# A change to a kernel

A Trainium2 kernel in raw Bass. Each change is traced through the code before it is run; then its result is given, and at the end why.

## The inputs

From the reference program:

~~~python
kernel_name = 'mk_vit_tower_d1_tok_img768_r4_b7b4ca'
~~~

The reference program's inputs, by name, type and shape:

~~~text
x: float32 [16, 3, 96, 96]
L0_tok_W: float32 [192, 768]
L0_tok_b: float32 [192]
L0_attn_w_in: float32 [192, 768]
L0_attn_b_in: float32 [768]
L0_attn_w_filt: float32 [64, 192]
L0_attn_b_filt: float32 [192]
L0_attn_w_short: float32 [192, 1, 3]
L0_attn_b_short: float32 [192]
L0_attn_w_out: float32 [192, 192]
L0_attn_b_out: float32 [192]
L0_ffn_router_w: float32 [192, 8]
L0_ffn_router_b: float32 [8]
L0_ffn_w1: float32 [8, 192, 288]
L0_ffn_b1: float32 [8, 288]
L0_ffn_w2: float32 [8, 288, 192]
L0_ffn_b2: float32 [8, 192]
~~~

## The kernel

This version passes the check below. Parts that the changes do not touch are left out, as marked.

~~~python
import math
import concourse.bass as bass
from concourse import mybir
from contextlib import ExitStack
D = 192
DA, DB = 128, 64
IMAGES, SEQ = 16, 36
TOK = IMAGES * SEQ
TT = [(s, min(128, TOK - s)) for s in range(0, TOK, 128)]
NT = len(TT)
PIX = 768
KP = PIX // 128
PAIRS = IMAGES // 2
PTOK = 2 * SEQ
POINTS = 54
PF = 2 * POINTS
HALF = TOK // 2
HIM = IMAGES // 2
TAPS = 64
E = 8
HID = 288
HC = E * HID // 128
GATE_COL = [(192, 128), (320, 128), (448, 128), (576, 128), (704, 64)]
P_BZA, P_BZB, P_BV1A, P_BV2A, P_BV2B, P_WSA, P_WSB, P_BSA, P_BSB, P_B1 = 0, 1, 2, 3, 4, 5, 8, 11, 12, 13
NPAR = P_B1 + HC
CHUNKS = [(0, 1), (2, 3, 4)]
EPS = 1e-5
LN2_STEP = 6
PIECES = 6
W1P = HC * 128 // PIECES
W2P = HC // PIECES
WARM = 11
RING = 5
G_LAG, DOWN_LAG = 1, 4
ROWS128 = dict(ident=128, tokb=D, par=NPAR, iota=E, rb=E, rw=2 * E)
ROWS65 = dict(waug=D, basis=2 * PF)
ROWS108 = dict(fwd=PF, inv=2 * PTOK)
# ... lines 38 to 44 left out
def build(nc, xt, tokw, win, binx, rows128, rows65, rows108, late128, b2, w1, w2, c_sel, out):
    f32, f32r, u32 = mybir.dt.float32, mybir.dt.float32r, mybir.dt.uint32
    ALU, ACT, AX = mybir.AluOpType, mybir.ActivationFunctionType, mybir.AxisListType
    ctx = ExitStack()
    with ctx:
        def sb(name, shape, dt=f32):
            return ctx.enter_context(nc.sbuf_tensor(name, shape, dt))
        def sem(name):
            return ctx.enter_context(nc.semaphore(name))
        x_s = sb("x_s", [128, KP * TOK])
        tokw_s = sb("tokw_s", [128, KP, D])
        win_s = sb("win_s", [128, 2, 4 * D])
        win_h = sb("win_h", [128, 2, 4 * D], f32r)
        win_l = sb("win_l", [128, 2, 4 * D], f32r)
# ... lines 59 to 63 left out
        ident_s, tokb_s, par_s, iota_s, rb_s = (pk128[:, at[n]] for n in ("ident", "tokb", "par", "iota", "rb"))
# ... lines 65 to 82 left out
        b2_l = sb("b2_l", [2 * E, D], f32r)
        sel_r = sb("sel_r", [2 * E, HC * 128], f32r)
        eps_s = sb("eps_s", [128, 1])
        minus_half = sb("minus_half", [128, 1])
        euler = sb("euler", [128, E * len(CHUNKS[-1])])
        idle = sb("idle", [128, 512], mybir.dt.bfloat16)
        h_s = sb("h_s", [128, NT, D])
# ... lines 90 to 93 left out
        mv = [sb(f"mv{n}", [128, NT, 2]) for n in range(2)]
        sd = [sb(f"sd{n}", [128, NT]) for n in range(2)]
        rs = [sb(f"rs{n}", [128, NT]) for n in range(2)]
        xn = [sb("xn", [128, NT, 2 * DA])] * 2
        xt32 = [sb("xt32", [128, 2, TOK])] * 2
        xth = [sb("xth", [128, 2, TOK], f32r)] * 2
        xtl = [sb("xtl", [128, TOK], f32r)] * 2
        spec_s = sb("spec_s", [PF, 2, D])
        xp_s = win_s[:PTOK + 1, :, :].rearrange("p a n -> p (a n)").rearrange("p (g d) -> p g d", d=D)
        p_s = [x_s[:PF, n * PAIRS * D:(n + 1) * PAIRS * D].rearrange("p (g d) -> p g d", d=D) for n in range(2)]
# ... lines 104 to 108 left out
        xs_a = sb("xs_a", [DA, TOK])
        xs_b = sb("xs_b", [DB, TOK])
# ... lines 111 to 127 left out
        CW = max(sum(TT[t][1] for t in ts) for ts in CHUNKS)
# ... lines 129 to 131 left out
        bank = [ctx.enter_context(nc.psum_tensor(f"bank{i}", [128, 512], f32)) for i in range(8)]
# ... lines 133 to 136 left out
        tok_done, spec_mm, tr_done, px_done, fwd_done, gate_mm, inv_done, wo_done = map(
            sem, ["tok_done", "spec_mm", "tr_done", "px_done", "fwd_done", "gate_mm", "inv_done", "wo_done"])
        tr2_done, rt_done, gtr_done, up_done, gb_done, down_done, acc_done = map(
            sem, ["tr2_done", "rt_done", "gtr_done", "up_done", "gb_done", "down_done", "acc_done"])
        win_hi, w1_hi, w2_hi, sm_hi, win_lo, w1_lo, w2_lo, sm_lo = map(
            sem, ["win_hi", "w1_hi", "w2_hi", "sm_hi", "win_lo", "w1_lo", "w2_lo", "sm_lo"])
        idle_set, powers_set = sem("idle_set"), sem("powers_set")
        eps_set, lg_set, spec_ev, h_ready, hb_ready, h2_ready = map(
            sem, ["eps_set", "lg_set", "spec_ev", "h_ready", "hb_ready", "h2_ready"])
        stat, var_ready, sd_ready, rs_ready, xn_ready, xt_ready, hi_ready, split = (
            [sem(f"{n}{k}") for k in (1, 2)] for n in
            ("stat", "var_ready", "sd_ready", "rs_ready", "xn_ready", "xt_ready", "hi_ready", "split"))
        px_ev, spec_mul, silu_done, gate_done, xs_mid, xs_step, y_done, yt_done = map(
            sem, ["px_ev", "spec_mul", "silu_done", "gate_done", "xs_mid", "xs_step", "y_done", "yt_done"])
        lg_ev, mx_ready, dl_ready, ix_ready, best, exp_done, sum_ready, ghl_ready, gT_ready = map(
# ... lines 152 to 155 left out
        NS = len(steps)
# ... lines 157 to 160 left out
            return stage[:, q, :].rearrange("p (a n) -> p a n", a=2)
        def piece2(q):
            return stage[:, q, :W2P * D].rearrange("p (j d) -> p j d", d=D)
        def tile_of(token):
            return token // 128
        block = ctx.enter_context(nc.Block())
        @block.sync
        def _(sp):
            def load_x(t):
                s, n = TT[t]
                sp.dma_start(x_s[:, KP * s:KP * (s + n)], xt[:, KP * s:KP * (s + n)]).then_inc(ld_x[t], 16)
            load_x(0)
            load_x(1)
            load_x(2)
            sp.dma_start(win_s[:, :, :], win).then_inc(ld_win, 16)
            load_x(3)
            load_x(4)
            for q in range(PIECES):
                sp.dma_start(stage[:, q, :], w1[:, q, :]).then_inc(ld_w1[q], 16)
            sp.wait_ge(win_lo, 2)
            sp.dma_start(xp_s[PTOK:PTOK + 1, :, :], binx.partition_broadcast(PAIRS).rearrange("(o g) d -> o g d", o=1)).then_inc(ld_binx, 16)
            for q in range(PIECES):
                sp.wait_ge(w1_lo, q + 1)
                sp.dma_start(stage[:, q, :W2P * D], w2[:, q, :]).then_inc(ld_w2[q], 16)
            for t, (s, n) in enumerate(TT):
                sp.wait_ge(fin_done, t + 1)
                sp.dma_start(out[s:s + n, :], o_s[:n, t, :]).then_inc(stored, 16)
            sp.wait_ge(stored, 16 * NT)
        @block.gpsimd
        def _(pool):
# ... lines 191 to 196 left out
            def low_w1(q):
                pool.wait_ge(w1_hi, q + 1)
                c = slice(q * W1P, (q + 1) * W1P)
                g.tensor_tensor(w1_l[:, :, c], piece1(q), w1_h[:, :, c].bitcast(f32), ALU.subtract).then_inc(w1_lo, 1)
            def low_w2(q):
                pool.wait_ge(w2_hi, q + 1)
                c = slice(q * W2P, (q + 1) * W2P)
                g.tensor_tensor(w2_l[:, c, :], piece2(q), w2_h[:, c, :].bitcast(f32), ALU.subtract).then_inc(w2_lo, 1)
            def with_bias(t):
                rows = TT[t][1]
                pool.wait_ge(h_ready, t + 1)
                g.tensor_tensor(hb_s[:rows, t, :], h_s[:rows, t, :], bout_s[:rows, :], ALU.add).then_inc(hb_ready, 1)
            pool.wait_ge(sm_hi, 2)
            g.tensor_tensor(rw_l[:, :, :], rw_s, rw_h[:, :, :].bitcast(f32), ALU.subtract).then_inc(sm_lo, 1)
            g.tensor_tensor(b2_l[:, :], b2_s[:, :], b2_h[:, :].bitcast(f32), ALU.subtract).then_inc(sm_lo, 1)
            for q in range(PIECES):
                low_w1(q)
            pool.wait_ge(ld_late, 16)
            with_bias(0)
            with_bias(1)
            def inverse_deviation(t):
                rows = TT[t][1]
                pool.wait_ge(var_ready[1], 2 * t + 2)
                g.tensor_tensor(rs[1][:rows, t:t + 1], mv[1][:rows, t, 1:2], minus_half[:rows, :], ALU.pow).then_inc(rs_ready[1], 1)
            def exponentials(c):
                ts = CHUNKS[c]
# ... lines 223 to 243 left out
        def _(act):
# ... lines 245 to 250 left out
            def cut_high(dst, src, done):
                nc.scalar.activation(dst, src, ACT.Copy).then_inc(done, 1)
            def deviation(t):
                rows = TT[t][1]
                act.wait_ge(var_ready[0], t + 1)
                nc.scalar.activation(sd[0][:rows, t:t + 1], mv[0][:rows, t, 1:2], ACT.Sqrt,
                                     bias=eps_s[:rows, :]).then_inc(sd_ready[0], 1)
            def high_w1(q):
                act.wait_ge(ld_w1[q], 16)
                cut_high(w1_h[:, :, q * W1P:(q + 1) * W1P], piece1(q), w1_hi)
            def high_w2(q):
                act.wait_ge(ld_w2[q], 16)
                cut_high(w2_h[:, q * W2P:(q + 1) * W2P, :], piece2(q), w2_hi)
            def evacuate(n, t, done, b):
                s, rows = TT[t]
                act.wait_ge(done, t + 1)
                src = bank[b][:, 0:256].rearrange("p (a c) -> p a c", a=2)[:, :, :rows]
                nc.scalar.activation(xt32[n][:, :, s:s + rows], src, ACT.Copy).then_inc(xt_ready[n], 1)
            act.wait_ge(eps_set, 1)
            act.wait_ge(ld_win, 16)
            cut_high(win_h[:, 0, :], win_s[:, 0, :], win_hi)
            deviation(0)
            cut_high(win_h[:, 1, :], win_s[:, 1, :], win_hi)
            deviation(1)
            evacuate(0, 0, tr_done, 2)
            deviation(2)
            evacuate(0, 1, tr_done, 3)
            act.wait_ge(ld_128, 16)
            act.wait_ge(ld_b2, 16)
            cut_high(rw_h[:, :, :], rw_s, sm_hi)
            cut_high(b2_h[:, :], b2_s[:, :], sm_hi)
            high_w1(0)
            deviation(3)
            evacuate(0, 2, tr_done, 2)
            high_w1(1)
            high_w1(2)
            deviation(4)
            def short_mid(h):
                act.wait_ge(xt_ready[0], (3, NT)[h])
                c = slice(h * HALF, (h + 1) * HALF)
                nc.scalar.activation(xs_a[:, c], xt32[0][:, 0, c], ACT.Identity, bias=par_s[:, P_BSA:P_BSA + 1],
                                     scale=par_s[:, P_WSA + 1:P_WSA + 2]).then_inc(xs_mid, 1)
                nc.scalar.activation(xs_b[:, c], xt32[0][0:DB, 1, c], ACT.Identity, bias=par_s[0:DB, P_BSB:P_BSB + 1],
                                     scale=par_s[0:DB, P_WSB + 1:P_WSB + 2]).then_inc(xs_mid, 1)
            def project(p):
                act.wait_ge(px_done, p + 1)
                nc.scalar.activation(xp_s[:PTOK, 2 * p:2 * p + 2, :], bank[4][:PTOK, :2 * D].rearrange("p (a d) -> p a d", a=2),
                                     ACT.Copy).then_inc(px_ev, 1)
            def silus(h):
                act.wait_ge(gate_mm, 5 * h + 1)
                nc.scalar.activation(zs_a[:, h, :], bank[6 + (5 * h) % 2][:, :HALF], ACT.Silu,
                                     bias=par_s[:, P_BZA:P_BZA + 1]).then_inc(silu_done, 1)
                act.wait_ge(gate_mm, 5 * h + 2)
                nc.scalar.activation(zs_b[64:128, h, :], bank[6 + (5 * h + 1) % 2][0:64, :HALF], ACT.Silu,
                                     bias=par_s[0:64, P_BZB:P_BZB + 1]).then_inc(silu_done, 1)
            project(0)
            high_w1(3)
            project(1)
            short_mid(0)
            silus(0)
            high_w1(4)
            evacuate(0, 3, tr_done, 3)
            high_w1(5)
            evacuate(0, 4, tr_done, 2)
            project(2)
            project(3)
            short_mid(1)
            high_w2(0)
            high_w2(1)
            silus(1)
            high_w2(2)
            high_w2(3)
            evacuate(1, 0, tr2_done, 4)
            evacuate(1, 1, tr2_done, 4)
            high_w2(4)
            high_w2(5)
            def gelu(i):
                c, j = steps[i]
                w = chunk_cols(c)[1]
                act.wait_ge(up_done, i + 1)
                if i >= RING:
                    act.wait_ge(gm_done, i - RING + 1)
                nc.scalar.activation(ge[:, i % RING, :w], bank[6 + i % 2][:, :w], ACT.Gelu,
                                     bias=par_s[:, P_B1 + j:P_B1 + j + 1]).then_inc(gelu_done, 1)
            def high(i):
                w = chunk_cols(steps[i][0])[1]
                act.wait_ge(gm_done, i + 1)
                if i >= RING:
                    act.wait_ge(down_done, i - RING + 1)
                nc.scalar.activation(gmh[:, i % RING, :w], gm[:, i % RING, :w], ACT.Copy).then_inc(gmh_done, 1)
            for i in range(NS + 1):
                if i < NS:
                    gelu(i)
                if i >= 1:
                    high(i - 1)
                if i in (LN2_STEP, LN2_STEP + 1, LN2_STEP + 2):
                    evacuate(1, 2 + i - LN2_STEP, tr2_done, 4)
        @block.vector
        def _(dve):
            v = nc.vector
            v.memset(idle[:, :], 0.0).then_inc(idle_set, 1)
            def filter_spectrum():
                dve.wait_ge(spec_mm, 1)
                v.tensor_copy(spec_s[:, :, :], bank[5][:PF, :2 * D].rearrange("p (a d) -> p a d", a=2)).then_inc(spec_ev, 1)
            def stats(n, t, src):
                rows = TT[t][1]
                v.bn_stats(st[n][:rows, t, :], src[:rows, t, :]).then_inc(stat[n], 1)
                dve.wait_ge(stat[n], t + 1)
                v.bn_aggr(mv[n][:rows, t, :], st[n][:rows, t, :]).then_inc(var_ready[n], 1)
                if n == 1:
                    dve.wait_ge(var_ready[1], 2 * t + 1)
                    v.tensor_scalar(mv[1][:rows, t, 1:2], mv[1][:rows, t, 1:2], EPS, None, ALU.add).then_inc(var_ready[1], 1)
            def embed(t):
                rows = TT[t][1]
                dve.wait_ge(tok_done, t + 1)
                v.tensor_tensor(h_s[:rows, t, :], bank[t % 2][:rows, :D], tokb_s[:rows, :], ALU.add).then_inc(h_ready, 1)
                dve.wait_ge(h_ready, t + 1)
                stats(0, t, h_s)
            def normalise(n, t, src):
                rows = TT[t][1]
                if n == 0:
                    dve.wait_ge(sd_ready[0], t + 1)
                    v.reciprocal(rs[n][:rows, t:t + 1], sd[n][:rows, t:t + 1]).then_inc(rs_ready[n], 1)
                dve.wait_ge(rs_ready[n], t + 1)
                v.tensor_scalar(xn[n][:rows, t, :DA], src[:rows, t, :DA], mv[n][:rows, t, 0:1], rs[n][:rows, t:t + 1],
                                ALU.subtract, ALU.mult).then_inc(xn_ready[n], 1)
                v.tensor_scalar(xn[n][:rows, t, DA:].rearrange("p (a d) -> p a d", a=2),
                                src[:rows, t:t + 1, DA:].broadcast_to([rows, 2, DB]), mv[n][:rows, t, 0:1],
                                rs[n][:rows, t:t + 1], ALU.subtract, ALU.mult).then_inc(xn_ready[n], 1)
            def cut(n, t):
                s, rows = TT[t]
                c = slice(s, s + rows)
                dve.wait_ge(xt_ready[n], t + 1)
                v.tensor_copy(xth[n][:, :, c], xt32[n][:, :, c]).then_inc(hi_ready[n], 1)
                dve.wait_ge(hi_ready[n], t + 1)
                v.tensor_tensor(xtl[n][:, c], xt32[n][:, 0, c], xth[n][:, 0, c].bitcast(f32), ALU.subtract).then_inc(split[n], 1)
                v.tensor_tensor(xth[n][64:128, 1, c], xt32[n][64:128, 1, c], xth[n][64:128, 1, c].bitcast(f32),
                                ALU.subtract).then_inc(split[n], 1)
            def spectrum(p):
                dve.wait_ge(fwd_done, p + 1)
                dve.wait_ge(spec_ev, 1)
                for k in range(2):
                    v.tensor_tensor(p_s[k][:, 2 * p:2 * p + 2, :], bank[5][:PF, :2 * D].rearrange("p (a d) -> p a d", a=2),
                                    spec_s[:, k:k + 1, :].broadcast_to([PF, 2, D]), ALU.mult).then_inc(spec_mul, 1)
            def short(h):
                im = slice(h * HIM, (h + 1) * HIM)
                for k, (xs, x, w) in enumerate(((xs_a, xt32[0][:, 0, :], P_WSA), (xs_b, xt32[0][0:DB, 1, :], P_WSB))):
                    rows = (DA, DB)[k]
                    xv = x.rearrange("p (b l) -> p b l", l=SEQ)[:, im, :]
                    sv = xs[:, :].rearrange("p (b l) -> p b l", l=SEQ)[:, im, :]
                    dve.wait_ge(xs_mid, 2 * h + k + 1)
                    v.scalar_tensor_tensor(sv[:, :, 1:], xv[:, :, :-1], par_s[0:rows, w:w + 1], sv[:, :, 1:],
                                           ALU.mult, ALU.add).then_inc(xs_step, 1)
                for k, (xs, x, w) in enumerate(((xs_a, xt32[0][:, 0, :], P_WSA), (xs_b, xt32[0][0:DB, 1, :], P_WSB))):
                    rows = (DA, DB)[k]
                    xv = x.rearrange("p (b l) -> p b l", l=SEQ)[:, im, :]
                    sv = xs[:, :].rearrange("p (b l) -> p b l", l=SEQ)[:, im, :]
                    dve.wait_ge(xs_step, 4 * h + k + 1)
                    v.scalar_tensor_tensor(sv[:, :, :-1], xv[:, :, 1:], par_s[0:rows, w + 2:w + 3], sv[:, :, :-1],
                                           ALU.mult, ALU.add).then_inc(xs_step, 1)
            def gates(h):
                b = [bank[6 + (5 * h + m) % 2] for m in range(5)]
                dve.wait_ge(silu_done, 2 * h + 2)
                v.scalar_tensor_tensor(u_b[:, h, :], b[1][64:128, :HALF], par_s[64:128, P_BZB:P_BZB + 1],
                                       zs_b[64:128, h, :], ALU.add, ALU.mult).then_inc(gate_done, 1)
                dve.wait_ge(gate_mm, 5 * h + 3)
                v.scalar_tensor_tensor(u_a[:, h, :], b[2][:, :HALF], par_s[:, P_BV1A:P_BV1A + 1],
                                       zs_a[:, h, :], ALU.add, ALU.mult).then_inc(gate_done, 1)
                dve.wait_ge(gate_mm, 5 * h + 4)
                dve.wait_ge(gate_done, 4 * h + 2)
                v.scalar_tensor_tensor(g_a[:, h, :], b[3][:, :HALF], par_s[:, P_BV2A:P_BV2A + 1],
                                       u_a[:, h, :], ALU.add, ALU.mult).then_inc(gate_done, 1)
                dve.wait_ge(gate_mm, 5 * h + 5)
                v.scalar_tensor_tensor(g_b[:, h, :], b[4][0:DB, :HALF], par_s[0:DB, P_BV2B:P_BV2B + 1],
                                       u_b[:, h, :], ALU.add, ALU.mult).then_inc(gate_done, 1)
            def mix(h):
                c = slice(h * HALF, (h + 1) * HALF)
                dve.wait_ge(gate_done, 4 * h + 4)
                dve.wait_ge(xs_step, 4 * h + 4)
                for k, (y, g, r) in enumerate(((y_a, g_a, DA), (y_b, g_b, DB))):
                    dve.wait_ge(inv_done, 2 * h + k + 1)
                    v.tensor_tensor(y[:, c], bank[k][:r, :HALF], g[:, h, :], ALU.mult).then_inc(y_done, 1)
                for k, (yt, y, xs) in enumerate(((yt_a, y_a, xs_a), (yt_b, y_b, xs_b))):
                    dve.wait_ge(y_done, 2 * h + k + 1)
                    v.tensor_tensor(yt[:, c], y[:, c], xs[:, c], ALU.add).then_inc(yt_done, 1)
            def residual(t):
                rows = TT[t][1]
                dve.wait_ge(wo_done, t + 1)
                dve.wait_ge(hb_ready, t + 1)
                v.tensor_tensor(h2_s[:rows, t, :], bank[2 + t % 2][:rows, :D], hb_s[:rows, t, :], ALU.add).then_inc(h2_ready, 1)
                dve.wait_ge(h2_ready, t + 1)
                stats(1, t, h2_s)
# ... lines 443 to 466 left out
            def gate_values(c):
                ts = CHUNKS[c]
                n, w = len(ts), slice(ts[0], ts[-1] + 1)
                dve.wait_ge(exp_done, c + 1)
                v.reduce_sum(se[:, w], ex[:, w, :], axis=AX.X).then_inc(sum_ready, 1)
                dve.wait_ge(best, 4 * c + 3)
                v.tensor_tensor(em[:, w, :], ex[:, w, :], mk[:, w, :], ALU.mult).then_inc(best, 1)
                dve.wait_ge(sum_ready, 2 * c + 1)
                v.reciprocal(re[:, w], se[:, w]).then_inc(sum_ready, 1)
                dve.wait_ge(best, 4 * c + 4)
                dve.wait_ge(sum_ready, 2 * c + 2)
                v.tensor_tensor(gt[:, w, :], em[:, w, :], re[:, w, None].broadcast_to([128, n, E]), ALU.mult).then_inc(ghl_ready, 1)
                dve.wait_ge(ghl_ready, 3 * c + 1)
                v.tensor_copy(ghl[:, w, 0:E].bitcast(f32r), gt[:, w, :]).then_inc(ghl_ready, 1)
                dve.wait_ge(ghl_ready, 3 * c + 2)
                v.tensor_tensor(ghl[:, w, E:2 * E], gt[:, w, :], ghl[:, w, 0:E], ALU.subtract).then_inc(ghl_ready, 1)
            def gates_down(c):
                s, cols = chunk_cols(c)
                dve.wait_ge(gtr_done, c + 1)
                v.tensor_copy(gT[:, s:s + cols], bank[5][:2 * E, :cols]).then_inc(gT_ready, 1)
            def weigh(i):
                w = chunk_cols(steps[i][0])[1]
                dve.wait_ge(gelu_done, i + 1)
                dve.wait_ge(gb_done, i + 1)
                v.tensor_tensor(gm[:, i % RING, :w], bank[i % 2][:, :w], ge[:, i % RING, :w], ALU.mult).then_inc(gm_done, 1)
# ... lines 492 to 503 left out
                    v.tensor_tensor(o_s[:rows, t, :], bank[2 + k][:rows, :D], h2_s[:rows, t, :], ALU.add).then_inc(fin_done, 1)
            dve.wait_ge(ld_128, 16)
            embed(0)
            dve.wait_ge(win_hi, 1)
            v.tensor_tensor(win_l[:, 0, :], win_s[:, 0, :], win_h[:, 0, :].bitcast(f32), ALU.subtract).then_inc(win_lo, 1)
            normalise(0, 0, h_s)
            embed(1)
            dve.wait_ge(win_hi, 2)
            v.tensor_tensor(win_l[:, 1, :], win_s[:, 1, :], win_h[:, 1, :].bitcast(f32), ALU.subtract).then_inc(win_lo, 1)
            normalise(0, 1, h_s)
            embed(2)
            cut(0, 0)
            normalise(0, 2, h_s)
            cut(0, 1)
            embed(3)
            cut(0, 2)
            normalise(0, 3, h_s)
            filter_spectrum()
            embed(4)
            spectrum(0)
            normalise(0, 4, h_s)
            gates(0)
            spectrum(1)
            cut(0, 3)
            cut(0, 4)
            short(0)
            mix(0)
            spectrum(2)
            residual(0)
            residual(1)
            spectrum(3)
            gates(1)
            normalise(1, 0, h2_s)
            normalise(1, 1, h2_s)
            short(1)
            cut(1, 0)
            cut(1, 1)
            mix(1)
            logits(0)
            residual(2)
            residual(3)
            gate_values(0)
            residual(4)
            gates_down(0)
            for i in range(NS + 1):
                if i < NS:
                    weigh(i)
                if i >= 1:
                    low(i - 1)
                if i in (0, 1, 2):
                    normalise(1, 2 + i, h2_s)
                if i in (LN2_STEP, LN2_STEP + 1, LN2_STEP + 2):
                    cut(1, 2 + i - LN2_STEP)
                if i == LN2_STEP + 4:
                    logits(1)
                if i == LN2_STEP + 6:
# ... lines 560 to 566 left out
        def _(pe):
            mm = nc.tensor.matmul
            def five(dst, rows, cols, n, w_h, w_l, x_side, start=True, stop=True):
                terms = ((xth[n][:, 0], w_h[:, 0]), (xth[n][:, 0], w_l[:, 0]), (xtl[n], w_h[:, 0]),
                         (xth[n][:, 1], w_h[:, 1]), (xth[n][:, 1], w_l[:, 1]))
                for k, (x, w) in enumerate(terms):
                    a, b = x[:, rows], w[:, cols]
                    if x_side == "moving":
                        a, b = b, a
                    last = mm(dst, a, b, start=start and k == 0, stop=stop and k == len(terms) - 1)
                return last
            pe.wait_ge(idle_set, 1)
            for _ in range(WARM):
                mm(bank[7][:, :], idle[:, :128], idle[:, :], start=True, stop=True)
            def filter_spectrum():
                pe.wait_ge(ld_65, 16)
                for k in range(2):
                    last = mm(bank[5][:PF, k * D:(k + 1) * D], basis_s[:, k, :], waug_s, start=True, stop=True)
                last.then_inc(spec_mm, 1)
            def embed(t):
                s, n = TT[t]
                pe.wait_ge(ld_x[t], 16)
                if t >= 2:
                    pe.wait_ge(h_ready, t - 1)
                for k in range(KP):
                    last = mm(bank[t % 2][:n, :D], x_s[:, KP * s + k * n:KP * s + (k + 1) * n], tokw_s[:, k, :],
                              start=k == 0, stop=k == KP - 1)
                last.then_inc(tok_done, 1)
            def transpose(n, t, b, done):
                rows = TT[t][1]
                pe.wait_ge(xn_ready[n], 2 * t + 2)
                if t >= 2 - n:
                    pe.wait_ge(xt_ready[n], t - 1 + n)
                nc.tensor.transpose(bank[b][:, 0:rows], xn[n][:rows, t, 0:DA], ident_s[:rows, :rows])
                nc.tensor.transpose(bank[b][:, 128:128 + rows], xn[n][:rows, t, DA:], ident_s[:rows, :rows]).then_inc(done, 1)
            def project(p):
                pe.wait_ge(split[0], 2 * (tile_of((2 * p + 2) * PTOK - 1) + 1))
                if p == 0:
                    pe.wait_ge(win_lo, 2)
                else:
                    pe.wait_ge(px_ev, p)
                for q in range(2):
                    g = 2 * p + q
                    last = five(bank[4][:PTOK, q * D:(q + 1) * D], slice(g * PTOK, (g + 1) * PTOK), slice(0, D), 0,
                                win_h, win_l, "stationary")
                last.then_inc(px_done, 1)
            def forward(p):
                pe.wait_ge(px_ev, p + 1)
                if p == 0:
                    pe.wait_ge(ld_binx, 16)
                    pe.wait_ge(ld_108, 16)
                    pe.wait_ge(spec_ev, 1)
                else:
                    pe.wait_ge(spec_mul, 2 * p)
                mm(bank[5][:PF, :2 * D], fwd_s, xp_s[:, 2 * p:2 * p + 2, :], start=True, stop=True).then_inc(fwd_done, 1)
            def gate(h, m):
                i = 5 * h + m
                if i >= 2:
                    j = i - 2
                    if j % 5 == 0:
                        pe.wait_ge(silu_done, 2 * (j // 5) + 1)
                    else:
                        pe.wait_ge(gate_done, 4 * (j // 5) + j % 5)
                c0, w = GATE_COL[m]
                five(bank[6 + i % 2][:w, :HALF], slice(h * HALF, (h + 1) * HALF), slice(c0, c0 + w), 0,
                     win_h, win_l, "moving").then_inc(gate_mm, 1)
            def inverse(h):
                pe.wait_ge(spec_mul, 4 * (h + 1))
                if h == 0:
                    pe.wait_ge(h_ready, NT)
                else:
                    pe.wait_ge(y_done, 2)
                for k, (d0, d1) in enumerate(((0, DA), (DA, D))):
                    for g in range(PAIRS // 2):
                        for part in range(2):
                            last = mm(bank[k][:d1 - d0, g * PTOK:(g + 1) * PTOK], p_s[part][:, h * PAIRS // 2 + g, d0:d1],
                                      inv_s[:, part, :], start=part == 0, stop=part == 1)
                    last.then_inc(inv_done, 1)
            def merge(t):
                s, n = TT[t]
                pe.wait_ge(yt_done, 2 * ((s + n - 1) // HALF + 1))
                if t < 2:
                    pe.wait_ge(xt_ready[0], NT)
                    pe.wait_ge(ld_late, 16)
                else:
                    pe.wait_ge(h2_ready, t - 1)
                b = bank[2 + t % 2][:n, :D]
                mm(b, yt_a[:, s:s + n], woa_s, start=True, stop=False)
                mm(b, yt_b[:, s:s + n], wob_s, start=False, stop=True).then_inc(wo_done, 1)
            def logits(c):
                if c == 0:
                    pe.wait_ge(sm_lo, 2)
                    pe.wait_ge(spec_mul, 8)
                else:
                    pe.wait_ge(gT_ready, 1)
                for t in CHUNKS[c]:
                    s, n = TT[t]
                    pe.wait_ge(split[1], 2 * (t + 1))
                    last = five(bank[5][:n, t * E:(t + 1) * E], slice(s, s + n), slice(0, E), 1, rw_h, rw_l, "stationary")
                last.then_inc(rt_done, 1)
            def gates_across(c):
                pe.wait_ge(ghl_ready, 3 * c + 3)
                s0 = chunk_cols(c)[0]
                for t in CHUNKS[c]:
                    s, n = TT[t]
                    last = nc.tensor.transpose(bank[5][:2 * E, s - s0:s - s0 + n], ghl[:n, t, :], ident_s[:n, :n])
                last.then_inc(gtr_done, 1)
# ... lines 674 to 725 left out
            embed(2)
            pe.wait_ge(ld_128, 16)
            transpose(0, 0, 2, tr_done)
            embed(3)
            transpose(0, 1, 3, tr_done)
            filter_spectrum()
            transpose(0, 2, 2, tr_done)
            project(0)
            embed(4)
            project(1)
            gate(0, 0)
            forward(0)
            gate(0, 1)
            gate(0, 2)
            forward(1)
            gate(0, 3)
            gate(0, 4)
            transpose(0, 3, 3, tr_done)
            transpose(0, 4, 2, tr_done)
            inverse(0)
            project(2)
            project(3)
            gate(1, 0)
            forward(2)
            gate(1, 1)
            merge(0)
            merge(1)
            forward(3)
            gate(1, 2)
            gate(1, 3)
            gate(1, 4)
            inverse(1)
            transpose(1, 0, 4, tr2_done)
            transpose(1, 1, 4, tr2_done)
            logits(0)
            for i in range(NS + DOWN_LAG):
                if i == 1:
                    merge(2)
                    merge(3)
                    merge(4)
                    gates_across(0)
                if i < NS:
                    up(i)
                if 0 <= i - G_LAG < NS:
                    spread(i - G_LAG)
                if i >= DOWN_LAG:
                    down(i - DOWN_LAG)
                if i in (LN2_STEP - 1, LN2_STEP, LN2_STEP + 1):
                    transpose(1, 3 + i - LN2_STEP, 4, tr2_done)
                if i == LN2_STEP + 3:
                    logits(1)
                if i == LN2_STEP + 7:
                    gates_across(1)
def constants():
# ... lines 780 to 797 left out
        rows, cols = slice(b * SEQ, (b + 1) * SEQ), slice(b * POINTS, (b + 1) * POINTS)
# ... lines 799 to 803 left out
    sel = np.tile((np.arange(E)[:, None] == expert[None, :]), (2, 1))
    made = dict(basis=basis.reshape(TAPS + 1, -1), fwd=fwd, inv=inv.reshape(PF, -1), ident=np.eye(128),
                iota=np.tile(np.arange(E), (128, 1)), sel=sel)
    return {n: np.ascontiguousarray(a, dtype=np.float32) for n, a in made.items()}
def kernel(x, L0_tok_W, L0_tok_b, L0_attn_w_in, L0_attn_b_in, L0_attn_w_filt, L0_attn_b_filt,
# ... lines 809 to 813 left out
    def split_rows(w, twice):
        return w[:DA], np.concatenate([w[DA:], w[DA:]]) if twice else w[DA:]
# ... lines 816 to 841 left out
    def all_rows(row):
        return np.tile(row, (128, 1))
# ... lines 844 to 855 left out
    args = [nc.dram_tensor(k, v.shape, mybir.dt.from_np(v.dtype), kind="ExternalInput").ap() for k, v in arrays.items()]
    out = nc.dram_tensor("out", (TOK, D), mybir.dt.float32, kind="ExternalOutput").ap()
# ... lines 858 to 861 left out
~~~

## The check

Each version is built for the chip and then run in the instruction-level simulator with its race detector on. The run must end, and the outputs must be finite and agree with the reference within bounds. A version can fail by a data race, a semaphore race, a deadlock, NaN or inf, wrong values, a read of memory that it has not written, or a refusal by the build. The simulator fills memory that was never written with NaN and refuses most reads of bytes that still belong to an earlier tile.

## Change 1, to the kernel above

~~~diff
--- before.py
+++ after.py
@@ -31,6 +31,7 @@
 W2P = HC // PIECES
 WARM = 11
 RING = 5
+TR2_BANK = (4, 2, 4, 5, 4)
 G_LAG, DOWN_LAG = 1, 4
 ROWS128 = dict(ident=128, tokb=D, par=NPAR, iota=E, rb=E, rw=2 * E)
 ROWS65 = dict(waug=D, basis=2 * PF)
@@ -83,6 +84,7 @@
         b2_l = sb("b2_l", [2 * E, D], f32r)
         sel_r = sb("sel_r", [2 * E, HC * 128], f32r)
         eps_s = sb("eps_s", [128, 1])
+        scrap = sb("scrap", [128, 1])
         minus_half = sb("minus_half", [128, 1])
         euler = sb("euler", [128, E * len(CHUNKS[-1])])
         idle = sb("idle", [128, 512], mybir.dt.bfloat16)
@@ -94,10 +96,10 @@
         mv = [sb(f"mv{n}", [128, NT, 2]) for n in range(2)]
         sd = [sb(f"sd{n}", [128, NT]) for n in range(2)]
         rs = [sb(f"rs{n}", [128, NT]) for n in range(2)]
-        xn = [sb("xn", [128, NT, 2 * DA])] * 2
-        xt32 = [sb("xt32", [128, 2, TOK])] * 2
-        xth = [sb("xth", [128, 2, TOK], f32r)] * 2
-        xtl = [sb("xtl", [128, TOK], f32r)] * 2
+        xn = sb("xn", [128, NT, 2 * DA])
+        xt32 = sb("xt32", [128, 2, TOK])
+        xth = sb("xth", [128, 2, TOK], f32r)
+        xtl = sb("xtl", [128, TOK], f32r)
         spec_s = sb("spec_s", [PF, 2, D])
         xp_s = win_s[:PTOK + 1, :, :].rearrange("p a n -> p (a n)").rearrange("p (g d) -> p g d", d=D)
         p_s = [x_s[:PF, n * PAIRS * D:(n + 1) * PAIRS * D].rearrange("p (g d) -> p g d", d=D) for n in range(2)]
@@ -143,9 +145,10 @@
         idle_set, powers_set = sem("idle_set"), sem("powers_set")
         eps_set, lg_set, spec_ev, h_ready, hb_ready, h2_ready = map(
             sem, ["eps_set", "lg_set", "spec_ev", "h_ready", "hb_ready", "h2_ready"])
-        stat, var_ready, sd_ready, rs_ready, xn_ready, xt_ready, hi_ready, split = (
+        xt_ready = sem("xt_ready")
+        stat, var_ready, sd_ready, rs_ready, xn_ready, hi_ready, split = (
             [sem(f"{n}{k}") for k in (1, 2)] for n in
-            ("stat", "var_ready", "sd_ready", "rs_ready", "xn_ready", "xt_ready", "hi_ready", "split"))
+            ("stat", "var_ready", "sd_ready", "rs_ready", "xn_ready", "hi_ready", "split"))
         px_ev, spec_mul, silu_done, gate_done, xs_mid, xs_step, y_done, yt_done = map(
             sem, ["px_ev", "spec_mul", "silu_done", "gate_done", "xs_mid", "xs_step", "y_done", "yt_done"])
         lg_ev, mx_ready, dl_ready, ix_ready, best, exp_done, sum_ready, ghl_ready, gT_ready = map(
@@ -161,6 +164,8 @@
             return stage[:, q, :].rearrange("p (a n) -> p a n", a=2)
         def piece2(q):
             return stage[:, q, :W2P * D].rearrange("p (j d) -> p j d", d=D)
+        def transposed(b, rows):
+            return bank[b][:, :256].rearrange("p (a c) -> p a c", a=2)[:, :, :rows]
         def tile_of(token):
             return token // 128
         block = ctx.enter_context(nc.Block())
@@ -206,6 +211,9 @@
                 rows = TT[t][1]
                 pool.wait_ge(h_ready, t + 1)
                 g.tensor_tensor(hb_s[:rows, t, :], h_s[:rows, t, :], bout_s[:rows, :], ALU.add).then_inc(hb_ready, 1)
+            for k in range(2):
+                pool.wait_ge(win_hi, k + 1)
+                g.tensor_tensor(win_l[:, k, :], win_s[:, k, :], win_h[:, k, :].bitcast(f32), ALU.subtract).then_inc(win_lo, 1)
             pool.wait_ge(sm_hi, 2)
             g.tensor_tensor(rw_l[:, :, :], rw_s, rw_h[:, :, :].bitcast(f32), ALU.subtract).then_inc(sm_lo, 1)
             g.tensor_tensor(b2_l[:, :], b2_s[:, :], b2_h[:, :].bitcast(f32), ALU.subtract).then_inc(sm_lo, 1)
@@ -261,36 +269,49 @@
             def high_w2(q):
                 act.wait_ge(ld_w2[q], 16)
                 cut_high(w2_h[:, q * W2P:(q + 1) * W2P, :], piece2(q), w2_hi)
-            def evacuate(n, t, done, b):
+            def cut_tile(n, t, done, b):
                 s, rows = TT[t]
                 act.wait_ge(done, t + 1)
-                src = bank[b][:, 0:256].rearrange("p (a c) -> p a c", a=2)[:, :, :rows]
-                nc.scalar.activation(xt32[n][:, :, s:s + rows], src, ACT.Copy).then_inc(xt_ready[n], 1)
+                nc.scalar.activation(xth[:, :, s:s + rows], transposed(b, rows), ACT.Copy).then_inc(hi_ready[n], 1)
+            def keep(t, b):
+                s, rows = TT[t]
+                nc.scalar.activation(xt32[:, :, s:s + rows], transposed(b, rows), ACT.Copy).then_inc(xt_ready, 1)
+            def load_table(function):
+                nc.scalar.activation(scrap[:, :], eps_s[:, :], function)
+            def filter_spectrum():
+                act.wait_ge(spec_mm, 1)
+                nc.scalar.activation(spec_s[:, :, :], bank[5][:PF, :2 * D].rearrange("p (a d) -> p a d", a=2),
+                                     ACT.Copy).then_inc(spec_ev, 1)
             act.wait_ge(eps_set, 1)
+            load_table(ACT.Sqrt)
+            deviation(0)
             act.wait_ge(ld_win, 16)
             cut_high(win_h[:, 0, :], win_s[:, 0, :], win_hi)
-            deviation(0)
+            deviation(1)
             cut_high(win_h[:, 1, :], win_s[:, 1, :], win_hi)
-            deviation(1)
-            evacuate(0, 0, tr_done, 2)
+            cut_tile(0, 0, tr_done, 2)
+            keep(0, 2)
             deviation(2)
-            evacuate(0, 1, tr_done, 3)
+            filter_spectrum()
+            cut_tile(0, 1, tr_done, 3)
+            keep(1, 3)
             act.wait_ge(ld_128, 16)
             act.wait_ge(ld_b2, 16)
             cut_high(rw_h[:, :, :], rw_s, sm_hi)
             cut_high(b2_h[:, :], b2_s[:, :], sm_hi)
             high_w1(0)
+            cut_tile(0, 2, tr_done, 2)
+            keep(2, 2)
             deviation(3)
-            evacuate(0, 2, tr_done, 2)
             high_w1(1)
-            high_w1(2)
             deviation(4)
+            load_table(ACT.Silu)
             def short_mid(h):
-                act.wait_ge(xt_ready[0], (3, NT)[h])
+                act.wait_ge(xt_ready, (3, NT)[h])
                 c = slice(h * HALF, (h + 1) * HALF)
-                nc.scalar.activation(xs_a[:, c], xt32[0][:, 0, c], ACT.Identity, bias=par_s[:, P_BSA:P_BSA + 1],
+                nc.scalar.activation(xs_a[:, c], xt32[:, 0, c], ACT.Identity, bias=par_s[:, P_BSA:P_BSA + 1],
                                      scale=par_s[:, P_WSA + 1:P_WSA + 2]).then_inc(xs_mid, 1)
-                nc.scalar.activation(xs_b[:, c], xt32[0][0:DB, 1, c], ACT.Identity, bias=par_s[0:DB, P_BSB:P_BSB + 1],
+                nc.scalar.activation(xs_b[:, c], xt32[0:DB, 1, c], ACT.Identity, bias=par_s[0:DB, P_BSB:P_BSB + 1],
                                      scale=par_s[0:DB, P_WSB + 1:P_WSB + 2]).then_inc(xs_mid, 1)
             def project(p):
                 act.wait_ge(px_done, p + 1)
@@ -304,24 +325,28 @@
                 nc.scalar.activation(zs_b[64:128, h, :], bank[6 + (5 * h + 1) % 2][0:64, :HALF], ACT.Silu,
                                      bias=par_s[0:64, P_BZB:P_BZB + 1]).then_inc(silu_done, 1)
             project(0)
+            silus(0)
+            project(1)
+            cut_tile(0, 3, tr_done, 3)
+            keep(3, 3)
+            cut_tile(0, 4, tr_done, 2)
+            keep(4, 2)
+            high_w1(2)
+            short_mid(0)
             high_w1(3)
-            project(1)
-            short_mid(0)
-            silus(0)
+            project(2)
             high_w1(4)
-            evacuate(0, 3, tr_done, 3)
+            project(3)
             high_w1(5)
-            evacuate(0, 4, tr_done, 2)
-            project(2)
-            project(3)
-            short_mid(1)
+            silus(1)
             high_w2(0)
             high_w2(1)
-            silus(1)
+            load_table(ACT.Gelu)
+            cut_tile(1, 0, tr2_done, TR2_BANK[0])
+            cut_tile(1, 1, tr2_done, TR2_BANK[1])
+            short_mid(1)
             high_w2(2)
             high_w2(3)
-            evacuate(1, 0, tr2_done, 4)
-            evacuate(1, 1, tr2_done, 4)
             high_w2(4)
             high_w2(5)
             def gelu(i):
@@ -344,14 +369,12 @@
                 if i >= 1:
                     high(i - 1)
                 if i in (LN2_STEP, LN2_STEP + 1, LN2_STEP + 2):
-                    evacuate(1, 2 + i - LN2_STEP, tr2_done, 4)
+                    t = 2 + i - LN2_STEP
+                    cut_tile(1, t, tr2_done, TR2_BANK[t])
         @block.vector
         def _(dve):
             v = nc.vector
             v.memset(idle[:, :], 0.0).then_inc(idle_set, 1)
-            def filter_spectrum():
-                dve.wait_ge(spec_mm, 1)
-                v.tensor_copy(spec_s[:, :, :], bank[5][:PF, :2 * D].rearrange("p (a d) -> p a d", a=2)).then_inc(spec_ev, 1)
             def stats(n, t, src):
                 rows = TT[t][1]
                 v.bn_stats(st[n][:rows, t, :], src[:rows, t, :]).then_inc(stat[n], 1)
@@ -372,19 +395,22 @@
                     dve.wait_ge(sd_ready[0], t + 1)
                     v.reciprocal(rs[n][:rows, t:t + 1], sd[n][:rows, t:t + 1]).then_inc(rs_ready[n], 1)
                 dve.wait_ge(rs_ready[n], t + 1)
-                v.tensor_scalar(xn[n][:rows, t, :DA], src[:rows, t, :DA], mv[n][:rows, t, 0:1], rs[n][:rows, t:t + 1],
+                v.tensor_scalar(xn[:rows, t, :DA], src[:rows, t, :DA], mv[n][:rows, t, 0:1], rs[n][:rows, t:t + 1],
                                 ALU.subtract, ALU.mult).then_inc(xn_ready[n], 1)
-                v.tensor_scalar(xn[n][:rows, t, DA:].rearrange("p (a d) -> p a d", a=2),
+                v.tensor_scalar(xn[:rows, t, DA:].rearrange("p (a d) -> p a d", a=2),
                                 src[:rows, t:t + 1, DA:].broadcast_to([rows, 2, DB]), mv[n][:rows, t, 0:1],
                                 rs[n][:rows, t:t + 1], ALU.subtract, ALU.mult).then_inc(xn_ready[n], 1)
             def cut(n, t):
                 s, rows = TT[t]
                 c = slice(s, s + rows)
-                dve.wait_ge(xt_ready[n], t + 1)
-                v.tensor_copy(xth[n][:, :, c], xt32[n][:, :, c]).then_inc(hi_ready[n], 1)
                 dve.wait_ge(hi_ready[n], t + 1)
-                v.tensor_tensor(xtl[n][:, c], xt32[n][:, 0, c], xth[n][:, 0, c].bitcast(f32), ALU.subtract).then_inc(split[n], 1)
-                v.tensor_tensor(xth[n][64:128, 1, c], xt32[n][64:128, 1, c], xth[n][64:128, 1, c].bitcast(f32),
+                if n == 0:
+                    dve.wait_ge(xt_ready, t + 1)
+                    src = xt32[:, :, c]
+                else:
+                    src = transposed(TR2_BANK[t], rows)
+                v.tensor_tensor(xtl[:, c], src[:, 0], xth[:, 0, c].bitcast(f32), ALU.subtract).then_inc(split[n], 1)
+                v.tensor_tensor(xth[64:128, 1, c], src[64:128, 1], xth[64:128, 1, c].bitcast(f32),
                                 ALU.subtract).then_inc(split[n], 1)
             def spectrum(p):
                 dve.wait_ge(fwd_done, p + 1)
@@ -394,14 +420,14 @@
                                     spec_s[:, k:k + 1, :].broadcast_to([PF, 2, D]), ALU.mult).then_inc(spec_mul, 1)
             def short(h):
                 im = slice(h * HIM, (h + 1) * HIM)
-                for k, (xs, x, w) in enumerate(((xs_a, xt32[0][:, 0, :], P_WSA), (xs_b, xt32[0][0:DB, 1, :], P_WSB))):
+                for k, (xs, x, w) in enumerate(((xs_a, xt32[:, 0, :], P_WSA), (xs_b, xt32[0:DB, 1, :], P_WSB))):
                     rows = (DA, DB)[k]
                     xv = x.rearrange("p (b l) -> p b l", l=SEQ)[:, im, :]
                     sv = xs[:, :].rearrange("p (b l) -> p b l", l=SEQ)[:, im, :]
                     dve.wait_ge(xs_mid, 2 * h + k + 1)
                     v.scalar_tensor_tensor(sv[:, :, 1:], xv[:, :, :-1], par_s[0:rows, w:w + 1], sv[:, :, 1:],
                                            ALU.mult, ALU.add).then_inc(xs_step, 1)
-                for k, (xs, x, w) in enumerate(((xs_a, xt32[0][:, 0, :], P_WSA), (xs_b, xt32[0][0:DB, 1, :], P_WSB))):
+                for k, (xs, x, w) in enumerate(((xs_a, xt32[:, 0, :], P_WSA), (xs_b, xt32[0:DB, 1, :], P_WSB))):
                     rows = (DA, DB)[k]
                     xv = x.rearrange("p (b l) -> p b l", l=SEQ)[:, im, :]
                     sv = xs[:, :].rearrange("p (b l) -> p b l", l=SEQ)[:, im, :]
@@ -504,12 +530,8 @@
                     v.tensor_tensor(o_s[:rows, t, :], bank[2 + k][:rows, :D], h2_s[:rows, t, :], ALU.add).then_inc(fin_done, 1)
             dve.wait_ge(ld_128, 16)
             embed(0)
-            dve.wait_ge(win_hi, 1)
-            v.tensor_tensor(win_l[:, 0, :], win_s[:, 0, :], win_h[:, 0, :].bitcast(f32), ALU.subtract).then_inc(win_lo, 1)
             normalise(0, 0, h_s)
             embed(1)
-            dve.wait_ge(win_hi, 2)
-            v.tensor_tensor(win_l[:, 1, :], win_s[:, 1, :], win_h[:, 1, :].bitcast(f32), ALU.subtract).then_inc(win_lo, 1)
             normalise(0, 1, h_s)
             embed(2)
             cut(0, 0)
@@ -518,33 +540,32 @@
             embed(3)
             cut(0, 2)
             normalise(0, 3, h_s)
-            filter_spectrum()
             embed(4)
-            spectrum(0)
             normalise(0, 4, h_s)
             gates(0)
+            spectrum(0)
+            cut(0, 3)
             spectrum(1)
-            cut(0, 3)
             cut(0, 4)
             short(0)
             mix(0)
-            spectrum(2)
             residual(0)
             residual(1)
-            spectrum(3)
-            gates(1)
+            spectrum(2)
             normalise(1, 0, h2_s)
             normalise(1, 1, h2_s)
-            short(1)
+            spectrum(3)
             cut(1, 0)
             cut(1, 1)
+            gates(1)
+            logits(0)
+            short(1)
             mix(1)
-            logits(0)
+            gate_values(0)
+            gates_down(0)
             residual(2)
             residual(3)
-            gate_values(0)
             residual(4)
-            gates_down(0)
             for i in range(NS + 1):
                 if i < NS:
                     weigh(i)
@@ -553,7 +574,8 @@
                 if i in (0, 1, 2):
                     normalise(1, 2 + i, h2_s)
                 if i in (LN2_STEP, LN2_STEP + 1, LN2_STEP + 2):
-                    cut(1, 2 + i - LN2_STEP)
+                    t = 2 + i - LN2_STEP
+                    cut(1, t)
                 if i == LN2_STEP + 4:
                     logits(1)
                 if i == LN2_STEP + 6:
@@ -567,8 +589,8 @@
         def _(pe):
             mm = nc.tensor.matmul
             def five(dst, rows, cols, n, w_h, w_l, x_side, start=True, stop=True):
-                terms = ((xth[n][:, 0], w_h[:, 0]), (xth[n][:, 0], w_l[:, 0]), (xtl[n], w_h[:, 0]),
-                         (xth[n][:, 1], w_h[:, 1]), (xth[n][:, 1], w_l[:, 1]))
+                terms = ((xth[:, 0], w_h[:, 0]), (xth[:, 0], w_l[:, 0]), (xtl, w_h[:, 0]),
+                         (xth[:, 1], w_h[:, 1]), (xth[:, 1], w_l[:, 1]))
                 for k, (x, w) in enumerate(terms):
                     a, b = x[:, rows], w[:, cols]
                     if x_side == "moving":
@@ -595,10 +617,19 @@
             def transpose(n, t, b, done):
                 rows = TT[t][1]
                 pe.wait_ge(xn_ready[n], 2 * t + 2)
-                if t >= 2 - n:
-                    pe.wait_ge(xt_ready[n], t - 1 + n)
-                nc.tensor.transpose(bank[b][:, 0:rows], xn[n][:rows, t, 0:DA], ident_s[:rows, :rows])
-                nc.tensor.transpose(bank[b][:, 128:128 + rows], xn[n][:rows, t, DA:], ident_s[:rows, :rows]).then_inc(done, 1)
+                if n == 1 and t == 3:
+                    pe.wait_ge(gT_ready, 1)
+                if n == 1 and t == 0:
+                    pe.wait_ge(px_ev, 4)
+                if n == 0 and t >= 2:
+                    pe.wait_ge(xt_ready, t - 1)
+                if n == 1 and t == 1:
+                    pe.wait_ge(h2_ready, 2)
+                if n == 1 and t >= 2:
+                    pe.wait_ge(split[1], 2 * (t - 1))
+                dst = transposed(b, rows)
+                nc.tensor.transpose(dst[:, 0], xn[:rows, t, 0:DA], ident_s[:rows, :rows])
+                nc.tensor.transpose(dst[:, 1], xn[:rows, t, DA:], ident_s[:rows, :rows]).then_inc(done, 1)
             def project(p):
                 pe.wait_ge(split[0], 2 * (tile_of((2 * p + 2) * PTOK - 1) + 1))
                 if p == 0:
@@ -645,8 +676,10 @@
             def merge(t):
                 s, n = TT[t]
                 pe.wait_ge(yt_done, 2 * ((s + n - 1) // HALF + 1))
+                if t == 2:
+                    pe.wait_ge(split[1], 4)
                 if t < 2:
-                    pe.wait_ge(xt_ready[0], NT)
+                    pe.wait_ge(xt_ready, NT)
                     pe.wait_ge(ld_late, 16)
                 else:
                     pe.wait_ge(h2_ready, t - 1)
@@ -657,8 +690,6 @@
                 if c == 0:
                     pe.wait_ge(sm_lo, 2)
                     pe.wait_ge(spec_mul, 8)
-                else:
-                    pe.wait_ge(gT_ready, 1)
                 for t in CHUNKS[c]:
                     s, n = TT[t]
                     pe.wait_ge(split[1], 2 * (t + 1))
@@ -726,44 +757,44 @@
             embed(2)
             pe.wait_ge(ld_128, 16)
             transpose(0, 0, 2, tr_done)
+            filter_spectrum()
+            transpose(0, 1, 3, tr_done)
             embed(3)
-            transpose(0, 1, 3, tr_done)
-            filter_spectrum()
             transpose(0, 2, 2, tr_done)
+            embed(4)
             project(0)
-            embed(4)
+            gate(0, 0)
+            gate(0, 1)
             project(1)
-            gate(0, 0)
             forward(0)
-            gate(0, 1)
+            transpose(0, 3, 3, tr_done)
             gate(0, 2)
+            gate(0, 3)
+            transpose(0, 4, 2, tr_done)
             forward(1)
-            gate(0, 3)
             gate(0, 4)
-            transpose(0, 3, 3, tr_done)
-            transpose(0, 4, 2, tr_done)
+            project(2)
             inverse(0)
-            project(2)
-            project(3)
             gate(1, 0)
-            forward(2)
             gate(1, 1)
             merge(0)
             merge(1)
+            project(3)
+            forward(2)
+            gate(1, 2)
             forward(3)
-            gate(1, 2)
+            transpose(1, 0, TR2_BANK[0], tr2_done)
+            transpose(1, 1, TR2_BANK[1], tr2_done)
             gate(1, 3)
+            logits(0)
             gate(1, 4)
             inverse(1)
-            transpose(1, 0, 4, tr2_done)
-            transpose(1, 1, 4, tr2_done)
-            logits(0)
             for i in range(NS + DOWN_LAG):
                 if i == 1:
+                    gates_across(0)
                     merge(2)
                     merge(3)
                     merge(4)
-                    gates_across(0)
                 if i < NS:
                     up(i)
                 if 0 <= i - G_LAG < NS:
@@ -771,7 +802,8 @@
                 if i >= DOWN_LAG:
                     down(i - DOWN_LAG)
                 if i in (LN2_STEP - 1, LN2_STEP, LN2_STEP + 1):
-                    transpose(1, 3 + i - LN2_STEP, 4, tr2_done)
+                    t = 3 + i - LN2_STEP
+                    transpose(1, t, TR2_BANK[t], tr2_done)
                 if i == LN2_STEP + 3:
                     logits(1)
                 if i == LN2_STEP + 7:
~~~

### Trace

1. Hunks, in order:
   - `TR2_BANK = (4, 2, 4, 5, 4)` is added, and a `scrap` [128,1] tile.
   - `xn`, `xt32`, `xth`, `xtl` become plain tensors (previously one tensor listed twice).
   - `xt_ready` becomes one semaphore.
   - A `transposed(b, rows)` view of a bank is added.
   - The `win_l` subtractions move from vector to gpsimd.
   - ACT: `cut_tile`, `keep`, `load_table`, `filter_spectrum` (bank 5 to `spec_s`), and a new order.
   - DVE: `cut` loses its copy and, for n = 1, reads PSUM; `spectrum(0)` moves after `gates(0)`; the later order changes.
   - PE: new waits in `transpose` and `merge`, `gT_ready` removed from `logits`, and a new order of gates, forwards, transposes, merges.

2. Space and names. `scrap` adds 4 bytes a partition; the four shared tensors keep their size. `load_table` reads `eps_s`, covered by `act.wait_ge(eps_set, 1)`, and nobody reads `scrap`. No undefined name appears in the printed parts.

3. `win_lo` on gpsimd. Does it read `win_s` too early? `pool.wait_ge(win_hi, k + 1)` follows ACT's cut, which waited `ld_win` 16. All operands are SBUF, which gpsimd can access. `win_s` is later overwritten as `xp_s`: the binx DMA waits `win_lo` 2, and ACT `project(0)` waits `px_done` 1, behind PE's `win_lo` 2. Ordered.

4. Stage-one tiles. `transpose(0, 2)` reuses bank 2 after `xt_ready` 1, raised by `keep(0, 2)`. That follows `cut_tile(0,0)` on ACT, whose queue is strict FIFO. Tile 3 waits `xt_ready` 2 for bank 3; tile 4 waits 3 for bank 2. DVE `cut(0, t)` waits both `hi_ready[0]` and `xt_ready` at t+1. Each count has one producer, ACT.

5. Does ACT's `filter_spectrum` block the start? It needs `spec_mm` 1, from PE after `transpose(0,0)`. That transpose needs `xn_ready[0]` 2 from `normalise(0,0)`, which needs `sd_ready[0]` 1; `deviation(0)` runs early on ACT. ACT's `deviation(2)` needs `embed(2)`, on PE ahead of `transpose(0,0)`; DVE reaches it after `normalise(0,1)`, served by `deviation(1)`. No cycle. `forward(0)` waits `spec_ev` 1 before overwriting bank 5.

6. The reordered middle. PE from `embed(4)`: `project(0)`, `gate(0,0)`, `gate(0,1)`, `project(1)`, `forward(0)`, `transpose(0,3)`, `gate(0,2)`, `gate(0,3)`, `transpose(0,4)`, `forward(1)`, `gate(0,4)`. DVE from there: `embed(4)`, `normalise(0,4)`, `gates(0)`, `spectrum(0)`, `cut(0,3)`, `spectrum(1)`. Walking PE:
   - `project(0)` needs `split[0]` 4 (token 143 is in tile 1) and `win_lo` 2: met. `gate(0,0)`, `gate(0,1)` have i < 2, so `gate_mm` reaches 2.
   - `project(1)` needs `split[0]` 6, from `cut(0,2)`: met; `px_ev` 1 from ACT `project(0)`: met.
   - `gate(0,2)`: i = 2, j = 0, `silu_done` 1; ACT `silus(0)` needs `gate_mm` 1 then 2: met. `gate_mm` becomes 3.
   - `gate(0,3)`: j = 1, `gate_done` 1. DVE `gates(0)` waits `silu_done` 2 and does `u_b`: met. `gate_mm` becomes 4.
   - `transpose(0,4)`: `xn_ready[0]` 10 from `normalise(0,4)`, ahead of `gates(0)`; `xt_ready` 3: met.

7. Next on PE is `forward(1)`. Its p > 0 branch is `pe.wait_ge(spec_mul, 2 * p)`, so `spec_mul` 2. Who raises it? Only the `v.tensor_tensor(p_s[k]...).then_inc(spec_mul, 1)` in DVE `spectrum`, twice per call, so `spectrum(0)` must finish. `spectrum(0)` now stands after `gates(0)` on DVE.

8. Can `gates(0)` finish first? It does `u_b` (`gate_done` 1), `u_a` after `gate_mm` 3 (`gate_done` 2), `g_a` after `gate_mm` 4 (`gate_done` 3), then `dve.wait_ge(gate_mm, 5 * h + 5)` with h = 0, meaning `gate_mm` 5. Each `gate` call raises it by 1, on the last matmul of `five`. The fifth is `gate(0, 4)`, which stands behind `forward(1)` on PE. A wait on the issuing stream holds everything behind it; the permitted LDWEIGHTS pull-ahead leaves matmuls in program order.

9. The cycle is therefore: PE waits for `spec_mul` 2, DVE holds that behind `gate_mm` 5, PE holds that behind the same wait. Could the earlier order have hidden it? There `spectrum(0)` preceded `gates(0)`, giving `spec_mul` 2 without `gate_mm`. Could another engine raise either semaphore? ACT and gpsimd printed code use neither increment, and the counts fit exactly: `inverse(1)` wants `spec_mul` 8, from four spectra of two, and ten gates make `gate_mm` 10. No spare increment fits.

10. The other engines at the stop: ACT passes `project(1)` and then waits at `cut_tile(0,3)`, which is served, and `cut_tile(0,4)`, also served. It reaches `short_mid(0)`, `high_w1(3)` and `project(2)`, where `px_done` 3 never comes because PE is stopped. Sync waits later on `fin_done`. Nothing releases PE.

11. Remaining places. Bank 2 for `transpose(1,1)`: `h2_ready` 2 covers `residual(0)`; `merge(2)` waits `split[1]` 4. Bank 4 for `transpose(1,0)`: `px_ev` 4 covers it, and tiles 2 and 4 wait `split[1]` 2 and 6. Bank 5 for `transpose(1,3)`: `gT_ready` 1 covers its entry. On exit, `logits(1)` begins with t = 2, waits only `split[1]` 6, and writes bank 5 columns 16 to 23, while `cut(1,3)` reads columns 0 to 255 and raises 7 and 8. The printed lines do not order these; waits of `up`, `spread` and `down` are left out. That is a likely race, at PE loop trip 9, far beyond the stop.

12. Weighing: the cycle between `forward(1)` and `gates(0)` is certain on every schedule and is met in the first half of the kernel. The bank 5 race is possible, but its instructions are never reached. The forecast is a hang, with PE at `spec_mul` 2 and DVE at `gate_mm` 5.

Verdict before the run: it deadlocks (chance of passing: 2 in 100).

### Result

The version failed with a data race.

~~~text
RaceCondition: Single-core race (core 0)
READ(xth) without proper synchronization with prior op WRITE(xth) which is Activation instruction #21, but this READ is only synchronized with Activation instructions through #17.
Prior Instruction I-187 : ACT Activation wait:S[tr_done]>=3 out=[dt.float32r@xth_set+256:[[1152, 128], [576, 2], [1, 128]]] in=[dt.float32@bank2_set:[[512, 128], [1, 256]], 0, 1, 0] func=ActivationFunctionType.Copy  update:S[hi_ready1]++1
Current Instruction I-1026 :  PE Matmult out=[dt.float32@bank6_set:[[512, 128], [1, 288]]] in=[dt.float32r@xth_set:[[1152, 128], [1, 288]], dt.float32r@win_h_set+192:[[1536, 128], [1, 128]]] start_tensor_calc=True stop_tensor_calc=False tile_size=(128, 128) tile_position=(0, 0) 
~~~

## Trying a fix

The PE matmul reads `xth` columns 0 to 287 with `win_h` from 192: `gate(0, 0)`. ACT #21 is `cut_tile(0, 2)` (offset 256, `tr_done` 3); PE is covered through #17, four instructions earlier, `keep(1, 3)`. Column 287 lies in tile 2, which needs `split[0]` 6. The change put `gate(0, 0)` before `project(1)`, whose wait supplied that 6; `project(0)` gives only 4. Half 1 has the same slip: `gate(1, 0)` needs 10, but `project(3)` moved behind it and `project(2)` gives 8. A wait inside `gate` covers both halves in any order. Step 9's cycle stands behind this race, so `forward(1)` must follow `gate(0, 4)`. Step 11's bank 5 overlap likely needs `split[1]` 8 before `logits(1)`.

~~~diff
--- before.py
+++ after.py
@@ -653,4 +653,5 @@
             def gate(h, m):
                 i = 5 * h + m
+                pe.wait_ge(split[0], 2 * (tile_of((h + 1) * HALF - 1) + 1))
                 if i >= 2:
                     j = i - 2
@@ -691,4 +692,6 @@
                     pe.wait_ge(sm_lo, 2)
                     pe.wait_ge(spec_mul, 8)
+                else:
+                    pe.wait_ge(split[1], 8)
                 for t in CHUNKS[c]:
                     s, n = TT[t]
@@ -772,6 +775,6 @@
             gate(0, 3)
             transpose(0, 4, 2, tr_done)
+            gate(0, 4)
             forward(1)
-            gate(0, 4)
             project(2)
             inverse(0)
~~~

The waits become 6 for half 0, raised by `cut(0, 2)`, and 10 for half 1, raised by `cut(0, 4)`; neither cut depends on the gate that waits. With `gate(0, 4)` first, `gates(0)` ends, `spectrum(0)` raises `spec_mul` to 2, and `forward(1)` runs. `logits(1)` already waits for 10 later in its own call, so 8 adds no cycle. The remaining risk is the left-out waits of `up` on banks 6 and 7 and the Pool order around `exponentials`. Chance of passing: 77 in 100.

The patched version passed the check.

The run confirms that the patched version is free of reported races and ends; it was not run on a chip. The `gate` wait cures the fault. "`forward(1)` must follow `gate(0, 4)`" is too strong: placing `spectrum(0)` on DVE ahead of the wait for `gate_mm` 5 would also break the cycle. The move gives up `forward(1)` ahead of `gate(0, 4)`. The `logits(1)` wait rests on left-out lines, and no run tested it alone.

## Why change 1 failed

The race's rule is the message's: a read must be synchronised with the earlier write. Before the change, the call order alone protected the gates, since `project(1)` and `project(3)` ran ahead of them. The hang's rule is that an in-order stream cannot pass a wait whose count needs work queued behind it; `spectrum(0)` ahead of `gates(0)` had kept that cycle open. The Trainium skill's architecture overview says engines run independently and that unsynchronised access to one memory is a real hazard, so a chip could multiply stale columns (not run).

The trace in hindsight. Step 6 went wrong. It passed the first gates with "`gate(0,0)`, `gate(0,1)` have i < 2, so `gate_mm` reaches 2". That checks bank reuse only and assumes the operands are ready. It then noted that `project(1)` needs `split[0]` 6, without asking who had proved tile 2 to the gates now ahead of it. Computing `slice(0, 288)` against a last awaited `split[0]` of 4 would have shown the race.

Steps 7 to 9 stand on the printed lines. That hang was not run, because the race is met earlier. Step 10 is loose on Sync: in that hang ACT stops at `project(2)` before `high_w1(4)`, so `w1_hi` ends at 4 and Sync would stop at `w1_lo` 5, before it reaches any `fin_done` wait.

Step 12 ranked the hang first only because this earlier read was missed. Step 11's bank 5 suspicion (likely, not run) is closed in the patched version by `pe.wait_ge(split[1], 8)` ahead of the loop in `logits(1)`, since `cut(1, 3)` raises 7 and 8.

To carry over. When calls on one engine are reordered, list the waits each call inherited from the calls formerly before it, and compare the column range it reads with the tiles those waits prove. Passing the semaphore that guards its output bank does not by itself prove that its operands are ready.
